# A change to a kernel

A Trainium2 kernel in raw Bass. Each change is traced through the code before it is run; then its result is given, and at the end why.

## The inputs

From the reference program:

~~~python
kernel_name = 'mk_xattn_seq_d4_seqx_r4_3f62eb'
~~~

The reference program's inputs, by name, type and shape:

~~~text
x: float32 [8, 512, 256]
ctx_768: float32 [8, 64, 192]
L0_xattn_Wq1: float32 [256, 1024]
L0_xattn_Wk1: float32 [256, 1024]
L0_xattn_Wv1: float32 [256, 1024]
L0_xattn_Wo1: float32 [1024, 256]
L0_xattn_bo1: float32 [256]
L0_xattn_Wq2: float32 [256, 1024]
L0_xattn_Wk2: float32 [192, 1024]
L0_xattn_Wv2: float32 [192, 1024]
L0_xattn_Wo2: float32 [1024, 256]
L0_xattn_bo2: float32 [256]
L0_xattn_Wp: float32 [256, 2048]
L0_xattn_bp: float32 [2048]
L0_xattn_W2: float32 [1024, 256]
L0_xattn_b2: float32 [256]
L0_xattn_g1: float32 [256]
L0_xattn_be1: float32 [256]
L0_xattn_g2: float32 [256]
L0_xattn_be2: float32 [256]
L0_xattn_g3: float32 [256]
L0_xattn_be3: float32 [256]
L1_xattn_pre_w1: float32 [192, 256]
L1_xattn_pre_w2: float32 [256, 256]
L1_xattn_norm_w: float32 [4, 256]
L1_xattn_in_proj_w: float32 [4, 1024, 256]
L1_xattn_conv_w: float32 [4, 512, 4]
L1_xattn_conv_b: float32 [4, 512]
L1_xattn_x_proj_w: float32 [4, 48, 512]
L1_xattn_dt_proj_w: float32 [4, 512, 16]
L1_xattn_dt_proj_b: float32 [4, 512]
L1_xattn_A_log: float32 [4, 512, 16]
L1_xattn_D_param: float32 [4, 512]
L1_xattn_out_proj_w: float32 [4, 256, 512]
L1_xattn_final_norm_w: float32 [256]
L2_xattn_ln1_w: float32 [256]
L2_xattn_ln1_b: float32 [256]
L2_xattn_ln2_w: float32 [192]
L2_xattn_ln2_b: float32 [192]
L2_xattn_ln3_w: float32 [256]
L2_xattn_ln3_b: float32 [256]
L2_xattn_Wq: float32 [256, 256]
L2_xattn_Wkv: float32 [192, 512]
L2_xattn_Wproj: float32 [256, 256]
L2_xattn_bproj: float32 [256]
L2_xattn_W1: float32 [256, 1024]
L2_xattn_b1: float32 [1024]
L2_xattn_W2: float32 [1024, 256]
L2_xattn_b2: float32 [256]
L3_xattn_Wq: float32 [256, 256]
L3_xattn_bq: float32 [256]
L3_xattn_Wk: float32 [256, 192]
L3_xattn_bk: float32 [256]
L3_xattn_Wv: float32 [256, 192]
L3_xattn_bv: float32 [256]
L3_xattn_Wd: float32 [256, 256]
L3_xattn_bd: float32 [256]
L3_xattn_g_q: float32 [256]
L3_xattn_be_q: float32 [256]
L3_xattn_g_kv: float32 [192]
L3_xattn_be_kv: float32 [192]
~~~

## The kernel

This version passes the check below. Parts that the changes do not touch are left out, as marked.

~~~python
from contextlib import ExitStack
import concourse.bass as bass
from concourse import mybir
F32 = mybir.dt.float32
ALU = mybir.AluOpType
ACT = mybir.ActivationFunctionType
AX = mybir.AxisListType
P = 128
B, T, D, DC = 8, 512, 256, 192
PRE, S1 = 64, 576
KD = D // P
M = 64
# ... lines 13 to 16 left out
LAYERS, DI, DS, DTR, TAPS = 4, 512, 16, 16, 4
# ... lines 18 to 34 left out
        self.before, self.n = 0, n
# ... lines 36 to 40 left out
        self.before, self.n = i * share + start, 0
class Core:
    def __init__(self, nc, ctx, dram):
        self.nc, self.ctx, self.dram, self.taken = nc, ctx, dram, []
        sb = lambda name, shape: ctx.enter_context(nc.sbuf_tensor(name, shape, F32))
        self.X = sb("X", [P, KD, B, S1])
        self.C = sb("C", [P, 2, B * M])
# ... lines 48 to 53 left out
        self.banks = ctx.enter_context(nc.psum_tensor("banks", [P, 8, 512], F32))
# ... lines 55 to 63 left out
    def sem(self, name):
        self.taken.append(self.nc.alloc_semaphore(name=name))
# ... lines 66 to 123 left out
        last = e.tensor_tensor(centred[0:r, k, :], ap, core.lane_v[0:r, 0:N], ALU.subtract)
# ... lines 125 to 129 left out
        last = e.scalar_tensor_tensor(out=out[0:r, k, :], in0=centred[0:r, k, :], scalar=core.v(g, k)[0:r, :],
                                      in1=std[0:r, :], op0=ALU.mult, op1=ALU.mult)
# ... lines 132 to 135 left out
        last = e.activation(squared[0:r, k, :], centred[0:r, k, :], ACT.Square)
    last.then_inc(nm.squared, 1)
def norm_root_act(e, core, nm, ln, S, n, std, N):
# ... lines 139 to 142 left out
    e.activation(std, lane, ACT.Exp, scale=-0.5).then_inc(ln.s_free, 1)
# ... lines 144 to 147 left out
        last = e.activation(out[0:r, k, :], out[0:r, k, :], ACT.Identity, bias=core.v(be, k)[0:r, :])
# ... lines 149 to 155 left out
    norm_scale_dve(e, core, nm, ln, S(), [r for r, _ in x], centred, std, out, g)
# ... lines 157 to 164 left out
UNITS = 2
LAG = 2
PAIRS = H0 // 2
def self_attention(core):
# ... lines 169 to 200 left out
    with core.nc.Block() as block:
        @block.sync
        def _(e):
# ... lines 204 to 210 left out
            e.dma_start(core.C[:, 0, :], d["ctxT"][0:P]).then_inc(core.loaded, 16)
            for r in (0, DC - P):
                e.dma_start(core.C[r:r + DC - P, 1, :], d["ctxT"][P:DC]).then_inc(core.loaded, 16)
            load_weights(e, core, 1, [(0, d["L0_xattn_Wq2"]), (2048, d["L0_xattn_Wk2"]), (4096, d["L0_xattn_Wv2"]),
                                      (6144, d["L0_xattn_Wo2"])])
            for at, n in ((2048, "Wk2"), (4096, "Wv2")):
                e.dma_start(core.weights[1][DC - P:2 * (DC - P), at + INNER:at + 2 * INNER], d[f"L0_xattn_{n}"][P:DC, :]).then_inc(core.w_loaded[1], 16)
# ... lines 218 to 328 left out
        def _(e):
# ... lines 330 to 338 left out
            def body(b, more):
                V.round(b, V_SHARE, V_BEGIN)
                for m in range(0, 8, 2):
                    e.wait_ge(ln.v_full, V(1))
                    e.tensor_scalar(q[:, m, :], core.lane_v, DH0 ** -0.5, None, ALU.mult).then_inc(ln.v_free, 1)
# ... lines 344 to 359 left out
                def reciprocal(h, u):
                    slot = 2 * (h % 2) + u
                    e.wait_ge(exp_done, b * (H0 * UNITS) + (h * UNITS + u + 1))
                    e.reciprocal(rsum[:, slot, :], sums[:, slot, :]).then_inc(rsum_ready, 1)
# ... lines 364 to 404 left out
        def _(e):
# ... lines 406 to 410 left out
            def take_key(m):
                e.wait_ge(ln.s_full, S(1))
                e.activation(k_[:, m, :], core.lane_s, ACT.Copy).then_inc(ln.s_free, 1)
                S.add()
            def take_mixed(p):
                e.wait_ge(ln.s_full, S(1))
                e.activation(q[:, p, :], core.lane_s, ACT.Copy).then_inc(ln.s_free, 1)
# ... lines 418 to 420 left out
            def body(b, more):
                S.round(b, S_SHARE, S_BEGIN)
                for m in range(1, 8, 2):
                    e.wait_ge(ln.s_full, S(1))
                    e.activation(q[:, m, :], core.lane_s, ACT.Copy, scale=DH0 ** -0.5).then_inc(ln.s_free, 1)
# ... lines 426 to 428 left out
                def take_turned(g, u):
                    t = 2 * (g % 2) + u
                    e.wait_ge(t_full, b * (4 * H0) + (4 * g + 2 * u + 2))
                    e.activation(probsT[:, 1, :, t * P:(t + 1) * P],
                                 core.banks[:, 5, :].rearrange("p (k q) -> p k q", k=4), ACT.Copy).then_inc(ts_free, 1)
                def exponential(h, u):
                    slot = 2 * (h % 2) + u
# ... lines 436 to 441 left out
                for h in range(H0 + LAG):
# ... lines 443 to 453 left out
                    if h in VALUES_AT:
                        for t in VALUES_AT[h]:
                            e.wait_ge(ln.s_full, S(1))
                            e.activation(v_[:, t, 512:1024], core.lane_s, ACT.Copy).then_inc(ln.s_free, 1)
# ... lines 458 to 463 left out
                    if more and g == VARIANCE_HEAD:
# ... lines 465 to 467 left out
                        e.activation(core.lane_s, core.lane_s, ACT.Exp, scale=-0.5).then_inc(nm.rstd, 1)
# ... lines 469 to 479 left out
        def _(e):
            for b in range(B):
                for n in range(H0 * UNITS):
                    slot = n % (2 * UNITS)
# ... lines 484 to 488 left out
def cross_attention_0(core):
# ... lines 490 to 523 left out
    banks = core.banks
# ... lines 525 to 534 left out
    S = in_turn([("var", 0)] + [(what, b + d) for b in range(B + 1) for what, d in (("var", 1), ("out1", -1)) if 0 <= b + d < B])
# ... lines 536 to 566 left out
    with core.nc.Block() as block:
# ... lines 568 to 596 left out
        def _(e):
            def scale(b):
                s_lane_read(e, ("var", b))
                own = normed[:, b % 2]
                e.tensor_tensor(own, own, std.unsqueeze(1).to_broadcast([P, KD, T]), ALU.mult).then_inc(nm.scaled, 1)
            scale(0)
            for n in range(TILES):
# ... lines 604 to 606 left out
                e.tensor_tensor(view, view, rowsum[:, t, :].unsqueeze(2).to_broadcast([P, heads, M]), ALU.mult).then_inc(p_ready, 1)
# ... lines 608 to 711 left out
        def _(e):
# ... lines 713 to 728 left out
            for i in range(FOLDED_K, MADE, 2):
                room(e, i)
                e.tensor_scalar(destination(i), source(i), width ** -0.5, None, ALU.mult).then_inc(copied[0], 1)
# ... lines 732 to 755 left out
        def _(e):
# ... lines 757 to 759 left out
            def root(b):
# ... lines 761 to 763 left out
                e.activation(std, lane_s, ACT.Exp, scale=-0.5).then_inc(ln.s_free, 1)
# ... lines 765 to 777 left out
            for i in range(1, FOLDED_K, 2):
                room(e, i)
                e.activation(destination(i), source(i), ACT.Copy).then_inc(copied[1], 1)
# ... lines 781 to 784 left out
            for i in range(FOLDED_K + 1, MADE, 2):
                room(e, i)
                e.activation(destination(i), source(i), ACT.Copy, scale=width ** -0.5).then_inc(copied[1], 1)
            for n in range(TILES + BEHIND_T):
                b, t = divmod(n, QT)
                if n < TILES:
                    e.wait_ge(shifted, n + 1)
                    e.activation(probs[:, t, :], probs[:, t, :], ACT.Exp).then_inc(exp_done, 1)
# ... lines 793 to 804 left out
def feed_forward(core, name, side, w1, w2, norm, b1, b2, gated, prefetch, beside=None, opening=None):
# ... lines 806 to 821 left out
    bank = lambda i: core.banks[:, 2 * groups[i][0] + nth(i) % 2, :]
    MEAN_AT, VARIANCE_AT = len(groups) // 4, len(groups) // 2
    before = lambda lane, i: sum(which == lane for which, _ in groups[:i])
# ... lines 825 to 828 left out
    with core.nc.Block() as block:
# ... lines 830 to 887 left out
        def _(e):
# ... lines 889 to 894 left out
            def body(b, more):
                V.round(b, V_SHARE, 1)
                S.round(b, S_SHARE, 1)
                for i, (which, m) in enumerate(groups):
# ... lines 899 to 906 left out
                    if gated:
                        e.wait_ge(ln.s_free, S())
                        e.scalar_tensor_tensor(out=hidden[:, m, :], in0=bank(i), scalar=core.v(b1, m), in1=gate[:, m % 2, :],
                                               op0=ALU.add, op1=ALU.mult).then_inc(ln.v_free, 1)
# ... lines 911 to 959 left out
class Prepend:
    def __init__(self, core, hidden):
        self.core, self.hidden = core, hidden
        self.hidden_full, self.gated = core.sem("pre_hidden_full"), core.sem("pre_gated")
        self.out_full, self.kept = core.sem("pre_out_full"), core.sem("pre_kept")
        self.w1, self.w2 = wview(core, 0, 6144, 2, D), wview(core, 0, 6656, 2, D)
    def project(self, e):
        core = self.core
        for m in range(KD):
            for k, r in enumerate(CROWS):
                mm = e.matmul(core.banks[:, m, :], self.w1[0:r, k, m * P:(m + 1) * P], core.C[0:r, k, :], start=(k == 0), stop=(k == 1))
            mm.then_inc(self.hidden_full, 1)
        e.wait_ge(self.gated, KD)
# ... lines 973 to 976 left out
        e.wait_ge(self.kept, KD)
    def gate(self, e):
        for m in range(KD):
            e.wait_ge(self.hidden_full, m + 1)
            e.activation(self.hidden[:, m, :], self.core.banks[:, m, :], ACT.Silu).then_inc(self.gated, 1)
    def keep(self, e):
        for m in range(KD):
            e.wait_ge(self.out_full, m + 1)
            e.tensor_copy(self.core.X[:, m, :, 0:PRE], self.core.banks[:, 2 + m, :].rearrange("p (b t) -> p b t", b=B)).then_inc(self.kept, 1)
def feed_forward_0(core):
    d = core.dram
    feed_forward(core, "ff0", 0, wview(core, 0, 0, 2, 2048), wview(core, 0, 4096, 8, D), ("g3", "be3"), "bp", "b2_0", True,
                 lambda e: load_mamba(e, core), lambda e: fold_taps(e, core), Prepend)
class Second:
    def __init__(self, core):
        name = "cross2"
        _, at = core.area(0, 4 * KD * T)
        self.context, at = core.area(at, 2, B * M)
        self.ctx_squared, at = core.area(at, 2, B * M)
        self.ctx_std, at = core.area(at, B * M)
        self.k_all, at = core.area(at, KD, B * M)
        self.v_all, at = core.area(at, B // 2, D)
        self.kblk, at = core.area(at, 2, KD, 8 * M)
# ... lines 1000 to 1024 left out
def bring_keys(e, two, b):
    for h in range(8):
        e.dma_start(two.kblk[HW2 * h:HW2 * h + HW2, b % 2, :, h * M:h * M + M],
                    two.k_all[HW2 * h:HW2 * h + HW2, :, b * M:(b + 1) * M]).then_inc(two.keys_in[b % 2], 16)
def bring_values(e, two, b):
    for h in range(2):
        own, f = slice(h * M, h * M + M), h * HW2
        e.dma_start(two.vblk[own, b % 2, :, f:f + HW2], two.v_heads[b % 2 * M:b % 2 * M + M, b // 2, :, f:f + HW2]) \
            .then_inc(two.values_in[b % 2], 16)
def cross_attention_2(core):
# ... lines 1035 to 1045 left out
    probs, at = core.area(at, QT, heads * M)
# ... lines 1047 to 1058 left out
    banks = core.banks
# ... lines 1060 to 1069 left out
    S = in_turn([("var", 0), ("query", 0)] + [
        (what, b + d) for b in range(B + 1) for what, d in (("var", 1), ("mix", -1), ("query", 1)) if 0 <= b + d < B and (what, b + d) != ("var", 0)] + [("out1", B - 1)])
# ... lines 1072 to 1083 left out
    with core.nc.Block() as block:
        @block.sync
        def _(e):
# ... lines 1087 to 1092 left out
            load_weights(e, core, 0, [(2048, core.dram["L2_xattn_W1"]), (4096, core.dram["L2_xattn_W2"])])
# ... lines 1094 to 1100 left out
        def _(e):
            def scale(b):
                s_lane_read(e, ("var", b))
                e.tensor_tensor(normed, centred[:, b % 2], std.unsqueeze(1).to_broadcast([P, KD, T]), ALU.mult).then_inc(nm.scaled, 1)
            scale(0)
            for n in range(TILES):
                b, t = divmod(n, QT)
                if b + 1 < B and t == 0:
                    scale(b + 1)
                view = groups(probs[:, t, :])
                e.wait_ge(rsum_ready, n + 1)
                e.tensor_tensor(view, view, rowsum[:, t, :].unsqueeze(2).to_broadcast([P, heads, M]), ALU.mult).then_inc(p_ready, 1)
# ... lines 1113 to 1202 left out
        def _(e):
# ... lines 1204 to 1216 left out
            for n in range(TILES + BEHIND_T):
                b, t = divmod(n, QT)
                if n < TILES:
# ... lines 1220 to 1224 left out
                    e.tensor_tensor(groups(probs[:, t, :]), groups(scores_of(n)), rowmax[:, t, :].unsqueeze(2).to_broadcast([P, heads, M]),
# ... lines 1226 to 1243 left out
        def _(e):
# ... lines 1245 to 1247 left out
            def root(b):
# ... lines 1249 to 1251 left out
                e.activation(std, lane_s, ACT.Exp, scale=-0.5).then_inc(ln.s_free, 1)
            def affine(b):
                e.wait_ge(nm.scaled, b + 1)
                for k in range(KD):
                    last = e.activation(normed[:, k, :], normed[:, k, :], ACT.Identity, scale=core.v("l1w", k), bias=core.v("l1b", k))
                last.then_inc(nm.ready, 1)
            def take_query(b):
                v_lane_full(e, ("query", b))
                e.activation(q[:, 0, :], lane_v, ACT.Copy, scale=width ** -0.5).then_inc(ln.v_free, 1)
                s_lane_full(e, ("query", b))
                e.activation(q[:, 1, :], lane_s, ACT.Copy, scale=width ** -0.5).then_inc(ln.s_free, 1)
            def take_mixed(b):
                v_lane_full(e, ("mix", b))
                e.activation(mixed[:, 0, :], lane_v, ACT.Copy).then_inc(ln.v_free, 1)
                s_lane_full(e, ("mix", b))
                e.activation(mixed[:, 1, :], lane_s, ACT.Copy).then_inc(ln.s_free, 1)
# ... lines 1268 to 1273 left out
            for n in range(TILES + BEHIND_T):
                b, t = divmod(n, QT)
                if n < TILES:
                    e.wait_ge(shifted, n + 1)
                    e.activation(probs[:, t, :], probs[:, t, :], ACT.Exp).then_inc(exp_done, 1)
# ... lines 1279 to 1284 left out
                if n >= BEHIND_T:
                    s = (n - BEHIND_T) % QT
                    e.wait_ge(t_full, n - BEHIND_T + 1)
                    e.activation(probsT[:, :, s * P:(s + 1) * P], banks[:, 4:6, :].rearrange("p a (c q) -> p (a c) q", c=4), ACT.Copy) \
# ... lines 1289 to 1297 left out
def load_second(e, core):
    d = core.dram
    kv = d["L2_xattn_Wkv"]
    load_weights(e, core, 0, [(512, kv[:, 0:D]), (1024, kv[:, D:2 * D]), (0, d["L2_xattn_Wq"]), (1536, d["L2_xattn_Wproj"])])
    core.second.w_count = core.w_count[0]
def load_last(e, core):
    d = core.dram
    load_weights(e, core, 1, [(0, d["L3_Wq"]), (512, d["L3_Wk"]), (1024, d["L3_Wv"]), (1536, d["L3_Wd"])])
def last_attention(core):
# ... lines 1307 to 1312 left out
    probs, at = core.area(at, 2, QT, 2 * M)
# ... lines 1314 to 1316 left out
    banks = core.banks
# ... lines 1318 to 1326 left out
    with core.nc.Block() as block:
# ... lines 1328 to 1341 left out
        def _(e):
# ... lines 1343 to 1350 left out
            def scores(p):
                if p >= 2:
                    e.wait_ge(added, 4 * (p - 1))
                for i in range(2):
                    b = 2 * p + i
                    e.wait_ge(centred_ready, b + 1)
                    for t in range(QT):
                        c = (2 * t + i) * M
                        for k in range(KD):
                            mm = e.matmul(banks[:, p % 2, c:c + M], centred[:, b % 4, k, t * P:(t + 1) * P],
                                          kqg[:, k, b * M:(b + 1) * M], start=(k == 0), stop=(k == KD - 1))
# ... lines 1362 to 1377 left out
            def mix(p):
                e.wait_ge(t_copied, p + 1)
                for i in range(4):
                    f, r = i // 2, M * (i % 2)
                    e.matmul(o_bank(p, i), vo[r:r + M, p, f * P:(f + 1) * P], probsT[r:r + M, :], start=True, stop=True).then_inc(o_full, 1)
# ... lines 1383 to 1391 left out
        def _(e):
# ... lines 1393 to 1398 left out
            def shift(p):
                groups = lambda a: a.rearrange("p (g m) -> p g m", m=M)
                spread = lambda a: a.unsqueeze(2).to_broadcast([P, 8, M])
# ... lines 1402 to 1406 left out
                e.tensor_tensor(groups(own), groups(banks[:, p % 2, :]), spread(rstd[:, p % 2, :]), ALU.mult).then_inc(soft, 1)
                e.wait_ge(soft, soft_at(p, "scaled"))
                e.tensor_tensor(probs[:, p % 2], probs[:, p % 2], offset[:, p, :].unsqueeze(1).to_broadcast([P, QT, 2 * M]), ALU.add) \
# ... lines 1410 to 1414 left out
            def normalise(p):
                own = probs[:, p % 2].rearrange("p t (g m) -> p (t g) m", m=M)
# ... lines 1417 to 1421 left out
                e.tensor_tensor(own, own, rowsum.unsqueeze(2).to_broadcast([P, 8, M]), ALU.mult).then_inc(soft, 1)
# ... lines 1423 to 1438 left out
        def _(e):
# ... lines 1440 to 1444 left out
            def root(p):
# ... lines 1446 to 1449 left out
                e.activation(rstd[:, p % 2, :], lane, ACT.Exp, scale=-0.5).then_inc(rooted, 1)
# ... lines 1451 to 1454 left out
            for p in range(pairs):
                own = probs[:, p % 2]
                e.wait_ge(soft, soft_at(p, "shifted"))
                e.activation(own, own, ACT.Exp).then_inc(exp_done, 1)
# ... lines 1459 to 1465 left out
                e.activation(probsT, banks[:, 3, :], ACT.Copy).then_inc(t_copied, 1)
TC = 512
CHUNKS = B * S1 // TC
STEPS = LAYERS * CHUNKS
BODIES = 2 * CHUNKS
UN = 64
PAIRS_N = UN // 2
GROUPS = DI // 64
SP_ = DS // 2
BY_POOL = ((0, 5), (0, 3, 6), (0, 4), (0, 2, 4))
NQ = sum(len(a) for a in BY_POOL)
ND = PAIRS_N - NQ
RING, BEHIND = 6, 3
# ... lines 1479 to 1493 left out
def vec_from(core, layer, first, last):
    return layer_of(core.dram["layer_vec"], layer)[:, LW[first][0]:LW[last][0] + LW[last][1]]
# ... lines 1496 to 1501 left out
def load_raw(e, core, layer):
    rows = core.dram["conv_rows"][layer]
    e.dma_start(fold_part(core, layer, TAPS - 1), core.dram["in_w"][layer].rearrange("(k p) n -> p k n", p=P)[:, :, 0:DI]) \
# ... lines 1505 to 1508 left out
def fold_taps(e, core):
    for layer in range(LAYERS):
        raw, taps = fold_part(core, layer, TAPS - 1), [fold_part(core, layer, j) for j in range(TAPS - 1)]
        e.wait_ge(core.taps_raw[layer % 2], RAW_LOAD * (layer // 2 + 1))
        for tap in taps:
            e.tensor_tensor(tap[:, 1, :], raw[:, 1, :], tap[:, 0, :], ALU.mult).then_inc(core.taps_folded, 1)
        e.wait_ge(core.taps_folded, layer * 7 + 3)
        for tap in taps:
            e.tensor_tensor(tap[:, 0, :], raw[:, 0, :], tap[:, 0, :], ALU.mult).then_inc(core.taps_folded, 1)
        e.wait_ge(core.taps_folded, layer * 7 + 6)
        e.tensor_tensor(raw, raw, fold_row(core, layer).unsqueeze(1).to_broadcast([P, KD, DI]), ALU.mult).then_inc(core.taps_folded, 1)
# ... lines 1520 to 1526 left out
def load_z(e, core, layer):
    e.dma_start(part(core, ZW_AT, KD, DI), tiled(core.dram["in_w"], layer)[:, :, DI:]).then_inc(core.z_loaded, 16)
def load_middle(e, core, layer):
    e.dma_start(part(core, XW_AT, KI, 48), tiled(core.dram["x_w"], layer)).then_inc(core.middle_loaded, 16)
    e.dma_start(core.weights[1][0:DTR, DTW_AT:DTW_AT + DI], layer_of(core.dram["dt_w"], layer)).then_inc(core.middle_loaded, 16)
    e.dma_start(layer_vec(core, "dt_b", "A_log"), vec_from(core, layer, "dt_b", "A_log")).then_inc(core.middle_loaded, 16)
def load_out(e, core, layer):
    e.dma_start(part(core, OUT_AT, KI, D), tiled(core.dram["out_w"], layer)).then_inc(core.out_loaded, 16)
# ... lines 1535 to 1537 left out
    core.first_loaded, core.middle_loaded = core.sem("first_loaded"), core.sem("middle_loaded")
    core.out_loaded, core.z_loaded = core.sem("out_loaded"), core.sem("z_loaded")
    core.taps_raw = [core.sem("taps_raw0"), core.sem("taps_raw1")]
    core.taps_folded, core.taps_stored = core.sem("taps_folded"), core.sem("taps_stored")
    core.taps = core.nc.dram_tensor("mamba_taps", (LAYERS, P, TAPS * KD * DI), F32, kind="Internal").ap()
# ... lines 1543 to 1554 left out
def val(N, per, off):
    l, j = N
    return l * (BODIES * per) + (j * per + off)
def table(*names):
    return {name: i for i, name in enumerate(names)}
LANE_V = table("E3", "C", "H1", "H2", "F0", "E1")
LANE_S = table("B0", "G", "H0", "H3", "E0", "E2")
LANE_Y = table("B1", "F2", "F1", "F3")
BEFORE_V, BEFORE_S = table("C", "E1"), table("E0", "E2")
V_BASE, S_BASE = len(BEFORE_V) + len(LANE_V), len(BEFORE_S) + len(LANE_S)
def v_at(N, name):
    return BEFORE_V[name] + 1 if N[1] == -2 else val(N, len(LANE_V), V_BASE + LANE_V[name] + 1)
def s_at(N, name):
    return BEFORE_S[name] + 1 if N[1] == -2 else val(N, len(LANE_S), S_BASE + LANE_S[name] + 1)
def v_before(N, name):
# ... lines 1570 to 1575 stand in the diff
    dt_rep, at = core.area(at, 2, 2, TC)
    u_rep, at = core.area(at, 2, 2, TC)
    x, at = core.area(at, 2, KI, TC)
    z, at = core.area(at, 2, KI, TC)
    dt, at = core.area(at, KI, TC)
    u, at = core.area(at, KI, TC)
    normed, at = core.area(at, 2, KD, TC + TAPS - 1)
    xdbl, at = core.area(at, TC)
    state, at = core.area(at, UN)
    decay, at = core.area(at, UN)
# ... lines 1586 to 1590 left out
    bc = core.weights[0][:, 0:SP_ * 2 * TC].rearrange("p (a c t) -> p a c t", a=SP_, c=2)
# ... lines 1592 to 1597 left out
    banks = core.banks
# ... lines 1599 to 1602 left out
    chunk = lambda c: X[:, :, (c % CHUNKS) * TC:(c % CHUNKS + 1) * TC]
    scratch = core.nc.dram_tensor("mamba_bc", (2, 2, DS, TC), F32, kind="Internal").ap()
    ln = Lanes(core, "mamba")
    S = lambda name: core.sem(f"mamba_{name}")
    set_up, cleared = S("set_up"), S("cleared")
    decay_exp, decay_ready, decay_set = S("decay_exp"), S("decay_ready"), S("decay_set")
    diag_ready = S("diag_ready")
    squared_ready, rstd, silu = S("squared"), S("rstd"), S("silu")
    bc_stored = S("bc_stored")
    bc_ready = [S(f"bc_ready{a}") for a in range(SP_ // 2)]
# ... lines 1613 to 1629 stand in the diff
    y_at = lambda N, name: val(N, len(LANE_Y), len(LANE_Y) + LANE_Y[name] + 1)
    y_free_at = lambda N, name: val(N, KI - 1, {"F3": 3, "F2": 4, "F1": 5}[name])
    early_at = lambda N, d=0: val(N, 1, 3 + d)
    u_done_at = lambda N, pair, d: val(N, KI, KI + 2 * pair + d)
    rep_at = lambda N, k: val(N, 256, 128 * (k // 2 + 1))
    previous = lambda N: (N[0], N[1] - 1)
    following = lambda N: (N[0], N[1] + 1)
    ring_pair = lambda n, j: ring[:, (n * PAIRS_N + j) % RING]
# ... lines 1638 to 1641 left out
    def project_x(e, m, half, c, lane, nb, full):
        p = reset_of(c)
        for j in ((3, 2), (1, 0))[half]:
            d = TAPS - 1 - j
            for a, b in ([(0, TC)] if p is None or d == 0 else [(0, p), (p + d, TC)] if p else [(d, TC)]):
                for k in range(KD):
                    mm = e.matmul(lane[:, a:b], conv_w[j][:, k, m * P:(m + 1) * P], nb[:, k, a + j:b + j],
                                  start=(d == 0 and k == 0), stop=(j == 0 and b == TC and k == KD - 1))
# ... lines 1650 to 1663 left out
    def mean_pe(e, N, nb):
        e.wait_ge(ln.v_free, v_before(N, "C"))
# ... lines 1666 to 1669 left out
    def late_pe(e, N, j, c, xi, nb, gone):
# ... lines 1671 to 1675 left out
        if j == PE_B[1]:
            if N[1] >= 0:
                e.wait_ge(gated, gated_at(previous(N), KI - 1))
# ... lines 1679 to 1694 left out
        if j == G_AT[0]:
            e.wait_ge(ln.s_free, s_before(N, "G"))
            e.wait_ge(silu, val(N, 2, 4))
# ... lines 1698 to 1705 left out
        if j == PE_F[2]:
            if N[1] >= 0:
                e.wait_ge(gated, gated_at(N, 0))
            project_z(e, N, 2, ybank[0], nb).then_inc(y_full, 1)
        if j == PE_F[1]:
            if N[1] >= 0:
                e.wait_ge(gated, gated_at(N, 1))
# ... lines 1713 to 1718 left out
        if j == PE_F[3]:
            if N[1] >= 0:
                e.wait_ge(gated, gated_at(N, 2))
# ... lines 1722 to 1724 left out
    def early_pe(e, N, j, c, nb):
        if j == PE_C:
            mean_pe(e, N, nb)
        if j == E_AT[0][0]:
            e.wait_ge(ln.s_free, s_before(N, "E0"))
            e.wait_ge(ln.v_free, v_at(N, "C"))
# ... lines 1731 to 1753 left out
    def soft_plus(e, N, pair):
        if N[1] >= 0:
            for s in range(2):
                e.wait_ge(rep_in[s], rep_at(N, 2 * pair))
        ts, tv = ((0, 1), (3, 2))[pair]
        e.wait_ge(ln.s_full, s_at(N, f"H{ts}"))
# ... lines 1760 to 1775 stand in the diff
        xc = chunk(c + CHUNKS - 1)[:, m, :] if N[1] >= 0 else scrap[:, 18 + 2 * m:20 + 2 * m]
        if m == 0:
            e.wait_ge(ln.s_full, s_at(N, "B0"))
            e.activation(xc, lane_s if N[1] >= 0 else lane_s[:, 0:2], ACT.Copy).then_inc(ln.s_free, 1)
        else:
            e.wait_ge(y_full, y_at(N, "B1"))
            e.activation(xc, ybank[1] if N[1] >= 0 else ybank[1][:, 0:2], ACT.Copy).then_inc(y_added, 1)
    def late_act(e, N, n, i, c, xi, zi, zn):
        if i == F_OUT[3] and N[1] >= 0:
            e.wait_ge(y_full, y_at(previous(N), "F3"))
            e.activation(zn[:, 3, :], ybank[0], ACT.Copy).then_inc(y_free, 1)
        if i == E_OUT[1]:
            e.wait_ge(ln.v_full, v_at(previous(N), "E1"))
            e.activation(xi[:, 1, :], lane_v, ACT.Identity, bias=lv("conv_b", 1)).then_inc(ln.v_free, 1)
        if i == E_OUT[2]:
            e.wait_ge(ln.s_full, s_at(previous(N), "E2"))
# ... lines 1792 to 1795 left out
        if i == SILU_AT[1]:
            if N[1] >= 0:
                e.wait_ge(y_free, y_free_at(N, "F3"))
                e.wait_ge(ln.v_free, v_at(previous(N), "F0"))
# ... lines 1800 to 1803 left out
        if i == SILU_AT[0]:
            e.wait_ge(ln.v_free, v_at(N, "E3"))
            e.wait_ge(ln.s_free, s_at(previous(N), "E2"))
# ... lines 1807 to 1811 left out
        if i == G_OUT:
            e.wait_ge(ln.s_full, s_at(N, "G"))
            if N[1] >= 0:
                e.wait_ge(bc_stored, val(N, 16, 16))
            e.activation(xdbl[0:48, :], lane_s[0:48, :], ACT.Copy).then_inc(ln.s_free, 1)
# ... lines 1817 to 1821 left out
        if i == F_OUT[2]:
            e.wait_ge(y_full, y_at(N, "F2"))
            e.activation(zi[:, 2, :], ybank[0], ACT.Copy).then_inc(y_free, 1)
        if i == F_OUT[1]:
            e.wait_ge(y_full, y_at(N, "F1"))
            e.activation(zi[:, 1, :], ybank[1], ACT.Copy).then_inc(y_free, 1)
        if i == F_OUT[0]:
            e.wait_ge(ln.v_full, v_at(N, "F0"))
            e.activation(zi[:, 0, :], lane_v, ACT.Copy).then_inc(ln.v_free, 1)
    SQUARE_AT, RSTD_AT, SCALE_AT = 5, (21, 23), 26
    def early_act(e, N, i, c, xe, nb, nb_before):
        if i == SQUARE_AT:
            if N[1] != -2:
                e.activation(nb[:, :, 0:TAPS - 1], nb_before[:, :, TC:], ACT.Copy)
            e.activation(nb[:, :, TAPS - 1:], chunk(c + 2), ACT.Square).then_inc(squared_ready, 1)
        if i == RSTD_AT[0]:
            e.wait_ge(ln.v_full, v_at(N, "C"))
            e.activation(lane_v, lane_v, ACT.Ln, bias=core.eps[:]).then_inc(rstd, 1)
        if i == RSTD_AT[1]:
            e.wait_ge(rstd, val(N, 2, 5))
            e.activation(lane_v, lane_v, ACT.Exp, scale=-0.5).then_inc(rstd, 1)
# ... lines 1843 to 1845 left out
    def early_dve(e, N, i, c, nb):
        if i == SCALE_AT:
            e.wait_ge(rstd, val(N, 2, 6))
        if i in (SCALE_AT, SCALE_AT + 1):
            k = i - SCALE_AT
            last = e.scalar_tensor_tensor(out=nb[:, k, TAPS - 1:], in0=chunk(c + 2)[:, k, :], scalar=lv("norm", k), in1=lane_v,
                                          op0=ALU.mult, op1=ALU.mult)
            if k == 1:
                last.then_inc(ln.v_free, 1)
    def gate(e, N, k, zi):
        e.wait_ge(summed, summed_at(N, SP_ * (k + 1) - 1))
        if k == 0:
            e.wait_ge(silu, val(N, 2, 3))
# ... lines 1859 to 1865 stand in the diff
        e.activation(decay_next, layer_vec(core, "A_log", "A_log"), ACT.Exp).then_inc(decay_exp, 1)
    def bound_decay(e):
        e.tensor_tensor(decay_next, decay_next, tiny.to_broadcast([P, UN]), ALU.add).then_inc(decay_ready, 1)
    def times_x(e, N, pair, xi, c):
        e.wait_ge(ln.s_free, s_at(N, ("H0", "H3")[pair]))
        e.wait_ge(ln.v_free, v_at(N, ("H1", "H2")[pair]))
        at = slice(2 * pair, 2 * pair + 2)
        e.tensor_tensor(u[:, at, :], dt[:, at, :], xi[:, at, :], ALU.mult).then_inc(u_done, 1)
        e.wait_ge(u_done, u_done_at(N, pair, 1))
        p = reset_of(c)
        e.tensor_tensor(scrap[:, 12:14] if p is None else dt[:, at, p], far, core.one[:, 0:2], ALU.mult).then_inc(u_done, 1)
    def build_diag(e):
        e.tensor_tensor(diag, core.ident[:].unsqueeze(1).to_broadcast([P, KI, P]),
                        layer_vec(core, "D", "D").unsqueeze(2).to_broadcast([P, KI, P]), ALU.mult).then_inc(diag_ready, 1)
    def spread_dt(e, k):
        s = k % 2
        for h in range(2):
            for q in range(2):
                e.dma_start(dt_rep[64 * q:64 * q + 64, s, h, :], dt[64 * h:64 * h + 64, k, :]).then_inc(rep_in[s], 16)
    def spread_u(e, k):
        s = k % 2
        for h in range(2):
            for q in range(2):
                e.dma_start(u_rep[64 * q:64 * q + 64, s, h, :], u[64 * h:64 * h + 64, k, :]).then_inc(rep_in[s], 16)
    def store_bc(e, N, b):
        e.wait_ge(ln.s_free, s_at(N, "G"))
# ... lines 1892 to 1897 stand in the diff
            store_bc(e, (0, -1), 0)
            e.wait_ge(bc_stored, 16)
            for a in range(2):
                for q in range(2):
                    load_bc(e, (0, -1), a, q, 0)
            e.wait_ge(u_done, u_done_at((0, -1), 0, 2))
            spread_dt(e, 0)
            spread_u(e, 0)
            for a in range(2, SP_):
# ... lines 1907 to 1909 left out
            for l in range(LAYERS // 2):
                for j in range(BODIES):
                    N, c = (l, j), j % CHUNKS
                    layer = l * 2 + j // CHUNKS
                    after = (l * 2 + 2) % LAYERS if j >= CHUNKS else l * 2 + 1
# ... lines 1915 to 1920 stand in the diff
                    spread_dt(e, 2)
                    spread_u(e, 2)
                    if c == CHUNKS - 2:
                        load_first(e, core, after)
                    store_bc(e, N, (j + 1) % 2)
                    e.wait_ge(scanned, scanned_at(N, 31))
                    spread_dt(e, 3)
                    e.wait_ge(bc_stored, val(N, 16, 32))
# ... lines 1929 to 1933 left out
                    e.wait_ge(scanned, scanned_at(N, 47))
# ... lines 1935 to 1937 left out
                    for a in range(SP_):
                        pair = 3 * SP_ + a
                        if by_pool(pair):
                            e.wait_ge(prod_q, prod_q_at(N, pair))
                        else:
                            e.wait_ge(prod_d, prod_d_at(N, pair))
                        load_bc(e, N, a, 0, (j + 1) % 2)
                        load_bc(e, N, a, 1, (j + 1) % 2)
            for a in range(SP_ // 2):
# ... lines 1947 to 1952 stand in the diff
            e.wait_ge(core.out_loaded, OUT_LOAD * (LAYERS + 1))
        @block.tensor
        def _(e):
            e.wait_ge(set_up, SET_UP)
            e.wait_ge(core.first_loaded, FIRST_LOAD)
            for j in range(PAIRS_N):
# ... lines 1959 to 1962 left out
            for j in range(PAIRS_N):
# ... lines 1964 to 1967 left out
            for l in range(LAYERS // 2):
                for n in range(BODIES):
                    N, c = (l, n), n % CHUNKS
                    layer = l * 2 + n // CHUNKS
                    for j in range(PAIRS_N):
                        k, a = j // SP_, j % SP_
# ... lines 1974 to 1987 left out
                        if by_pool(j):
# ... lines 1989 to 1991 left out
                        for h in range(2):
                            mm = e.matmul(ybank[k % 2][64 * h:64 * h + 64, :], fold, ring_pair(n, j)[:, h, :], start=False, stop=(a == SP_ - 1))
                        mm.then_inc(summed, 1)
            N = (LAYERS // 2, 0)
            e.wait_ge(gated, gated_at(previous(N), KI - 1))
# ... lines 1997 to 2001 left out
        def _(e):
            e.memset(state, 0.0).then_inc(set_up, 1)
# ... lines 2004 to 2009 left out
            e.memset(scrap[:, 3:4], 0.0).then_inc(gated, 1)
# ... lines 2011 to 2017 left out
            for l in range(LAYERS // 2):
                for n in range(BODIES):
                    N, c = (l, n), n % CHUNKS
                    layer = l * 2 + n // CHUNKS
                    for i in range(UN):
                        j, h = i // 2, i % 2
                        k, a = j // SP_, j % SP_
# ... lines 2025 to 2027 left out
                        for f in range(KI - 1):
                            if i == 16 * (f + 1) + 7:
                                gate(e, N, f, z[:, n % 2])
                        if i == 7:
                            gate(e, previous(N), KI - 1, z[:, (n + 1) % 2])
# ... lines 2033 to 2039 stand in the diff
                            times_c(e, N, n, j - 1, 1)
                        if h == 1 and not by_pool(j):
                            e.wait_ge(scanned, scanned_at(N, i - 1))
                            times_c(e, N, n, j, 0)
                        if h == 1 and j == PAIRS_N - 1 and not by_pool(j):
                            e.wait_ge(scanned, scanned_at(N, i))
                            times_c(e, N, n, j, 1)
            N = (LAYERS // 2, 0)
            gate(e, previous(N), KI - 1, z[:, (BODIES - 1) % 2])
            for m in range(KD):
                e.wait_ge((ln.s_full, ln.v_full)[m], (s_at(previous(N), "E2"), v_at(previous(N), "E1"))[m] + 1)
# ... lines 2051 to 2053 left out
        def _(e):
# ... lines 2055 to 2063 left out
            for l in range(LAYERS // 2):
                for n in range(BODIES):
                    N, c = (l, n), n % CHUNKS
                    layer = l * 2 + n // CHUNKS
                    if c == 0:
                        e.wait_ge(da_full, da_full_at(previous(N), UN - 1))
                        e.wait_ge(decay_ready, layer + 1)
                        e.activation(decay, decay_next, ACT.Copy, scale=-1.0).then_inc(decay_set, 1)
                        e.wait_ge(decay_set, layer + 1)
                    for i in range(UN):
                        j, h = i // 2, i % 2
                        k, a = j // SP_, j % SP_
# ... lines 2076 to 2084 stand in the diff
                            e.wait_ge(core.first_loaded, layer * FIRST_LOAD + 2 * FIRST_LOAD)
                        late_act(e, N, n, i, c, x[:, (n + 1) % 2], z[:, (n + 1) % 2], z[:, n % 2])
                        early_act(e, N, i, c, x[:, n % 2], normed[:, n % 2], normed[:, (n + 1) % 2])
                        if c == CHUNKS - 1 and i == 41:
                            next_decay_act(e)
        @block.gpsimd
        def _(e):
# ... lines 2092 to 2100 left out
            for l in range(LAYERS // 2):
                for n in range(BODIES):
                    N, c = (l, n), n % CHUNKS
                    layer = l * 2 + n // CHUNKS
                    for j in range(PAIRS_N):
                        k, a = j // SP_, j % SP_
                        if k == 0:
                            e.wait_ge(bc_ready[a // 2], val(N, 64, 64))
                        if a == 0:
                            e.wait_ge(rep_in[k % 2], rep_at(N, k))
                        e.wait_ge(summed, val(N, PAIRS_N, j + 1))
                        e.tensor_tensor(ring_pair(n, j), u_rep[:, k % 2], bc[:, a, 0, :].unsqueeze(1).to_broadcast([P, 2, TC]), ALU.mult) \
                            .then_inc(fed, 1)
                        q = j - BEHIND
                        if q >= 0 and by_pool(q):
                            e.wait_ge(kept, prod_q_at(N, q))
                            e.tensor_tensor(ring_pair(n, q), ring_pair(n, q), bc[:, q % SP_, 1, :].unsqueeze(1).to_broadcast([P, 2, TC]), ALU.mult) \
# ... lines 2118 to 2127 left out
def final_norm(core):
    two, last = Second(core), Third(core)
    core.second, core.third = two, last
# ... lines 2131 to 2135 left out
    banks = core.banks
    with core.nc.Block() as block:
# ... lines 2138 to 2146 left out
        def _(e):
# ... lines 2148 to 2154 left out
            for k, r in CTX_ROWS:
                mm = e.matmul(banks[:, 0, :], core.mean_c[0:r, :], core.C[0:r, k, :], start=(k == 0), stop=(k == 1))
# ... lines 2157 to 2223 left out
        def _(e):
            def root(b):
# ... lines 2226 to 2230 left out
                e.activation(lane(b), lane(b), ACT.Exp, scale=-0.5).then_inc(rooted, 1)
# ... lines 2232 to 2243 left out
            e.activation(two.ctx_std, banks[:, 1, :], ACT.Exp, scale=-0.5).then_inc(two.ctx_act, 1)
# ... lines 2245 to 2255 left out
            e.activation(two.k_all[:, 1, :], banks[:, 3, :], ACT.Copy).then_inc(two.copied[1], 1)
# ... lines 2257 to 2261 left out
            e.activation(two.v_all[:, 2:4, :], banks[:, 5, :].rearrange("p (a n) -> p a n", a=2), ACT.Copy).then_inc(two.copied[1], 1)
            root(6)
            e.wait_ge(last.made, MADE["v1"])
            e.activation(last.vT[:, 1, :], banks[:, 3, :], ACT.Copy).then_inc(last.act, 1)
            root(7)
            for m in range(KD):
                e.wait_ge(last.made, MADE["q0"] + m)
                e.activation(last.kq[:, m, :], banks[:, m, :], ACT.Copy).then_inc(last.act, 1)
            e.wait_ge(last.made, MADE["o1"])
            e.activation(last.vo[:, 2:4, :], banks[:, 5, :].rearrange("p (a n) -> p a n", a=2), ACT.Copy).then_inc(last.act, 1)
        @block.vector
        def _(e):
            def scale(b):
                e.wait_ge(rooted, b + 1)
                for k in range(KD):
                    x = core.X[:, k, b, PRE:S1]
                    done = e.scalar_tensor_tensor(out=x, in0=x, scalar=core.v("final", k), in1=lane(b), op0=ALU.mult, op1=ALU.mult)
                done.then_inc(scaled, 1)
            e.wait_ge(two.ctx_full, 1)
            for k, r in CTX_ROWS:
                done = e.tensor_tensor(two.context[0:r, k, :], core.C[0:r, k, :], banks[0:r, 0, :], ALU.subtract)
            done.then_inc(two.ctx_dve, 1)
            ones = core.one[:, 0:1].to_broadcast([P, P])
            for k in range(KD):
                e.tensor_scalar(last.beq_rep[:, k, :], ones, core.v("beq", k), None, ALU.mult)
                e.tensor_scalar(last.bq_rep[:, k, :], ones, core.v("bq", k), None, ALU.mult)
            scale(0)
            scale(1)
            e.wait_ge(two.ctx_act, 3)
            e.wait_ge(two.ctx_dve, 1)
            for to, gain, ready in ((last.context, "gkv", last.dve), (two.context, "l2w", two.ctx_dve)):
                for k, r in CTX_ROWS:
                    done = e.scalar_tensor_tensor(out=to[0:r, k, :], in0=two.context[0:r, k, :], scalar=core.v(gain, k)[0:r, :],
                                                  in1=two.ctx_std[0:r, :], op0=ALU.mult, op1=ALU.mult)
                done.then_inc(ready, 1)
            scale(2)
            scale(3)
            e.wait_ge(two.kv_full, 1)
            e.tensor_copy(two.k_all[:, 0, :], banks[:, 2, :]).then_inc(two.copied[0], 1)
            scale(4)
# ... lines 2302 to 2305 left out
            scale(5)
            e.wait_ge(last.made, MADE["v0"])
            e.tensor_copy(last.vT[:, 0, :], banks[:, 2, :]).then_inc(last.dve, 1)
            scale(6)
            scale(7)
            for m in range(KD):
                e.wait_ge(last.act, MADE_ACT["q0"] + m)
                e.tensor_scalar(last.kqg[:, m, :], last.kq[:, m, :], core.v("gq", m), None, ALU.mult).then_inc(last.dve, 1)
# ... lines 2314 to 2321 left out
def start(core):
    d = core.dram
    c_ready = core.const_ready
    with core.nc.Block() as block:
# ... lines 2326 to 2331 left out
        def _(e):
            e.memset(core.mean_d[:], 1.0 / D).then_inc(c_ready, 1)
            e.memset(core.mean_c[:], 1.0 / DC).then_inc(c_ready, 1)
# ... lines 2335 to 2342 left out
def build(nc, dram, out):
    with ExitStack() as ctx:
        core = Core(nc, ctx, dram)
        core.out = out
        start(core)
        for stage in STAGES:
            first = len(core.taken)
            stage(core)
            if stage is mamba:
                core.release(first)
def layouts(i):
    import numpy as np
    cols = lambda a, w=P: np.asarray(a).reshape(-1, w).T
    def tall(a):
        return np.concatenate([np.asarray(a), np.zeros(2 * P - DC, np.float32)]).reshape(2, P).T
# ... lines 2358 to 2360 left out
    layer_parts = {
        "norm": per_layer(g("L1_xattn_norm_w")[..., None]), "conv_b": per_layer(g("L1_xattn_conv_b")[..., None]),
        "dt_b": per_layer(g("L1_xattn_dt_proj_b")[..., None]),
        "D": per_layer(g("L1_xattn_D_param")[..., None]), "A_log": g("L1_xattn_A_log").reshape(LAYERS, GROUPS, 64, SP_, 2).transpose(0, 4, 2, 1, 3).reshape(LAYERS, P, -1),
# ... lines 2365 to 2377 left out
    a = {
        "xT": g("x").transpose(2, 0, 1), "ctxT": g("ctx_768").transpose(2, 0, 1).reshape(DC, B * M),
# ... lines 2380 to 2391 left out
def kernel(**inputs):
# ... lines 2393 to 2396 left out
    dram = {n: nc.dram_tensor(f"in_{n}", a.shape, F32, kind="ExternalInput").ap() for n, a in arrays.items()}
    out = nc.dram_tensor("out_T", (D, B, T), F32, kind="ExternalOutput").ap()
    build(nc, dram, out)
    r = run_bass_kernel_spmd(nc, [{f"in_{n}": a for n, a in arrays.items()}], core_ids=[0])
    return r.results[0]["out_T"].transpose(1, 2, 0)
~~~

## The check

Each version is built for the chip and then run in the instruction-level simulator with its race detector on. The run must end, and the outputs must be finite and agree with the reference within bounds. A version can fail by a data race, a semaphore race, a deadlock, NaN or inf, wrong values, a read of memory that it has not written, or a refusal by the build. The simulator fills memory that was never written with NaN and refuses most reads of bytes that still belong to an earlier tile. The race detector takes semaphore waits and drains, with what follows from them, as order. Queue order serves between TensorE's matmuls and transposes, except in the row-tile case below; on another engine it does not order a compute instruction's write after an earlier compute instruction's read, whatever the distance. It also counts as data races, when nothing orders them, two engines on one PSUM bank and 32-partition quadrant, reads included; two matmuls from different row tiles of one tiling mode into one bank and quadrant; and two Pool instructions in which different Q7 cores both read or both write the same 16 partitions, the cores being counted from each operand's start partition. A wait on an engine's compute instruction covers its earlier compute instructions. Most reads of SBUF or PSUM bytes last written under another tensor's name are refused, padding included.

## Change 1, to the kernel above

~~~diff
--- before.py
+++ after.py
@@ -1570,6 +1570,15 @@
     return BEFORE_V[name] if N[1] == -2 else val(N, len(LANE_V), V_BASE + LANE_V[name])
 def s_before(N, name):
     return BEFORE_S[name] if N[1] == -2 else val(N, len(LANE_S), S_BASE + LANE_S[name])
+def decay_slots():
+    slot, earlier, last = [], [], [None, None, None]
+    for g in range(STEPS * PAIRS_N):
+        slots = range(3) if g < (STEPS - 1) * PAIRS_N else range(2)
+        s = min(slots, key=lambda t: -1 if last[t] is None else last[t])
+        slot.append(s)
+        earlier.append(last[s])
+        last[s] = g
+    return slot, earlier
 def mamba(core):
     at = 0
     ring, at = core.area(at, RING, 2, TC)
@@ -1613,17 +1622,22 @@
     u_done, kept, saved = S("u_done"), S("kept"), S("saved")
     rep_in = [S("rep_in0"), S("rep_in1")]
     da_full, fed, scanned, prod_d, prod_q, summed = S("da_full"), S("fed"), S("scanned"), S("prod_d"), S("prod_q"), S("summed")
-    gated = S("gated")
+    gated, context_back = S("gated"), S("context_back")
     y_full, y_free, y_added = S("y_full"), S("y_free"), S("y_added")
     by_pool = lambda j: j % SP_ in BY_POOL[j // SP_]
     d_index = lambda j: sum(not by_pool(i) for i in range(j))
     q_index = lambda j: sum(by_pool(i) for i in range(j))
-    slot_of = lambda i: 2 * (i // 2 % 2) + i % 2
+    slot, earlier = decay_slots()
+    decays = [banks[:, 0:2, :], banks[:, 2:4, :], core.C[:]]
+    pair_at = lambda N, j: val(N, PAIRS_N, j)
+    decay_pair = lambda N, j: decays[slot[pair_at(N, j)]]
+    step_of = lambda g: (0, g // PAIRS_N)
+    last_in_c = max(g for g in range(STEPS * PAIRS_N) if slot[g] == 2)
     da_full_at = lambda N, i: val(N, UN, i + 1)
     fed_at = lambda N, j: val(N, PAIRS_N, j + 2)
     scanned_at = lambda N, i: val(N, UN, i + 1)
     prod_d_at = lambda N, j: val(N, ND, d_index(j) + 3)
-    saved_at = lambda N, j: val(N, ND, d_index(j) + 3)
+    saved_at = lambda N, j: val(N, ND, d_index(j) + 1)
     prod_q_at = lambda N, j: val(N, NQ, q_index(j) + 1)
     summed_at = lambda N, j: val(N, PAIRS_N, j + RING + 1)
     gated_at = lambda N, k: val(N, KI, k + 3)
@@ -1760,16 +1774,23 @@
         e.activation(dt[:, ts, :], lane_s, ACT.Softplus, bias=lv("dt_b", ts)).then_inc(ln.s_free, 1)
         e.wait_ge(ln.v_full, v_at(N, f"H{tv}"))
         e.activation(dt[:, tv, :], lane_v, ACT.Softplus, bias=lv("dt_b", tv)).then_inc(ln.v_free, 1)
-    def slots_free(e, N, n, j):
-        M, j = (N, j - 2) if j >= 2 else (previous(N), PAIRS_N + j - 2)
-        m = n if M[1] == N[1] else n - 1
-        if N[1] >= 0 and by_pool(j):
+    def keep_state(e, g):
+        M, j = step_of(g), g % PAIRS_N
+        if by_pool(j):
             e.wait_ge(scanned, scanned_at(M, 2 * j + 1))
-            e.activation(state[:, 2 * j:2 * j + 2], ring_pair(m, j)[:, :, TC - 1], ACT.Copy).then_inc(kept, 1)
-        elif N[1] >= 0:
-            s = slot_of(2 * j)
+            e.activation(state[:, 2 * j:2 * j + 2], ring_pair(M[1], j)[:, :, TC - 1], ACT.Copy).then_inc(kept, 1)
+        else:
             e.wait_ge(prod_d, prod_d_at(M, j))
-            e.activation(state[:, 2 * j:2 * j + 2], banks[:, s:s + 2, TC - 1], ACT.Copy).then_inc(saved, 1)
+            e.activation(state[:, 2 * j:2 * j + 2], decay_pair(M, j)[:, :, TC - 1], ACT.Copy).then_inc(saved, 1)
+    def slots_free(e, N, j):
+        g = earlier[pair_at(N, j)]
+        if g is None:
+            return
+        before = earlier[pair_at(N, j) - 1]
+        for m in range(0 if before is None else before + 1, g + 1):
+            keep_state(e, m)
+        M, j = step_of(g), g % PAIRS_N
+        if not by_pool(j):
             e.wait_ge(saved, saved_at(M, j))
     RESIDUAL = (19, 18)
     def residual(e, N, m, c):
@@ -1859,7 +1880,7 @@
         e.tensor_tensor(zi[:, k, :], ybank[k % 2], zi[:, k, :], ALU.mult).then_inc(gated, 1)
     def times_c(e, N, n, j, h):
         i = 2 * j + h
-        last = e.tensor_tensor(ring_pair(n, j)[:, h, :], banks[:, slot_of(i), :], bc[:, j % SP_, 1, :], ALU.mult)
+        last = e.tensor_tensor(ring_pair(n, j)[:, h, :], decay_pair(N, j)[:, h, :], bc[:, j % SP_, 1, :], ALU.mult)
         if h == 1:
             last.then_inc(prod_d, 1)
     def next_decay_act(e):
@@ -1892,6 +1913,12 @@
         e.dma_start(scratch[b].rearrange("c s t -> (c s) t"), xdbl[DTR:DTR + 2 * DS, :]).then_inc(bc_stored, 16)
     def load_bc(e, N, a, q, b):
         e.dma_start(bc[64 * q:64 * q + 64, a, :, :], scratch[b][:, 2 * a + q, :].partition_broadcast(64)).then_inc(bc_ready[a // 2], 16)
+    def reload_context(e):
+        M, j = step_of(last_in_c), last_in_c % PAIRS_N
+        e.wait_ge(saved, saved_at(M, j)) if not by_pool(j) else e.wait_ge(scanned, scanned_at(M, 2 * j + 1))
+        e.dma_start(core.C[:, 0, :], core.dram["ctxT"][0:P]).then_inc(context_back, 16)
+        for r in (0, DC - P):
+            e.dma_start(core.C[r:r + DC - P, 1, :], core.dram["ctxT"][P:DC]).then_inc(context_back, 16)
     with core.nc.Block() as block:
         @block.sync
         def _(e):
@@ -1915,6 +1942,8 @@
                     e.wait_ge(summed, summed_at(previous(N), PAIRS_N - 1))
                     spread_dt(e, 1)
                     spread_u(e, 1)
+                    if pair_at(N, 0) == (STEPS - 1) * PAIRS_N:
+                        reload_context(e)
                     if c == CHUNKS - 1:
                         load_z(e, core, after)
                     e.wait_ge(scanned, scanned_at(N, 15))
@@ -1947,6 +1976,7 @@
                 e.wait_ge(bc_ready[a], 64 * (STEPS + 1))
             e.wait_ge(rep_in[0], 128 * (2 * STEPS + 1))
             e.wait_ge(rep_in[1], 128 * 2 * STEPS)
+            e.wait_ge(context_back, 48)
             e.wait_ge(core.first_loaded, FIRST_LOAD * (LAYERS + 1))
             e.wait_ge(core.z_loaded, Z_LOAD * (LAYERS + 1))
             e.wait_ge(core.middle_loaded, MIDDLE_LOAD * (LAYERS + 1))
@@ -2033,7 +2063,7 @@
                         if h == 0:
                             e.wait_ge(fed, fed_at(N, j))
                         e.wait_ge(da_full, da_full_at(N, i))
-                        da, ub = banks[:, slot_of(i), :], ring_pair(n, j)[:, h, :]
+                        da, ub = decay_pair(N, j)[:, h, :], ring_pair(n, j)[:, h, :]
                         e.tensor_tensor_scan(ub if by_pool(j) else da, da, ub, state[:, i:i + 1], ALU.mult, ALU.add).then_inc(scanned, 1)
                         if h == 0 and j > 0 and not by_pool(j - 1):
                             e.wait_ge(scanned, scanned_at(N, i - 1))
@@ -2076,9 +2106,9 @@
                         if i % 16 == 0:
                             e.wait_ge(rep_in[k % 2], rep_at(N, k))
                         if h == 0:
-                            slots_free(e, N, n, j)
+                            slots_free(e, N, j)
                         f = (2 * k + h) * SP_ + a
-                        e.activation(banks[:, slot_of(i), :], dt_rep[:, k % 2, h, :], ACT.Exp, scale=decay[:, f:f + 1]).then_inc(da_full, 1)
+                        e.activation(decay_pair(N, j)[:, h, :], dt_rep[:, k % 2, h, :], ACT.Exp, scale=decay[:, f:f + 1]).then_inc(da_full, 1)
                         if c == CHUNKS - 1 and i == H_OUT[0]:
                             e.wait_ge(core.middle_loaded, layer * MIDDLE_LOAD + 2 * MIDDLE_LOAD)
                         if c == CHUNKS - 2 and i == E_OUT[0]:
~~~

### Trace

1. The diff, in order.
- `decay_slots` is new: a Python table giving each global pair g = 0..1151 a slot 0, 1 or 2, and the pair that held the slot before.
- `context_back` is a new semaphore. `slot_of` goes; `decays` holds banks 0:2, banks 2:4 and `core.C[:]`. `saved_at` offset changes from 3 to 1.
- `slots_free` is split: `keep_state` copies the final scan column into `state`; `slots_free` then waits.
- `times_c`, the scan and the ACT exponential address `decay_pair`.
- `reload_context` DMAs `ctxT` back into C in the last step; the sync tail waits `context_back` 48.

2. Slot table. CHUNKS = 8·576/512 = 9, STEPS = 36, PAIRS_N = 32, so g runs to 1151 and the last step begins at 1120. All three `last` are None at first, so g=0,1,2 take slots 0,1,2 and then g%3 with earlier = g-3. 1117 takes slot 1, 1118 slot 2, 1119 slot 0. At 1120 only slots 0 and 1 remain: slot 1 is older, earlier = 1117. 1121 takes slot 0, earlier 1119. 1122 takes slot 1, earlier 1120. So `last_in_c` = 1118.

3. Is any pair's state skipped or kept twice? g=3: `before` = earlier[2] = None, range(0,1) keeps 0. g=4: before 0, keeps 1. g=1120: before = earlier[1119] = 1116, keeps 1117. g=1121: before = 1117, keeps 1118 and 1119. g=1122: keeps 1120. g=1151 keeps 1149. Only 1150 and 1151 are not kept, and no later step reads their state. Every pair is kept once, in ascending order.

4. Do the indices agree across `l`? `step_of(g)` gives (0, 0..35), and `val` with l=0 gives the same number as l=1, j-18, since `val` is l·18·per + j·per + off. `ring_pair(M[1], j)` uses (n·32+j)%6; 18·32 = 576 is a multiple of 6, so global and local n name the same ring entry.

5. The `saved` count. The old code saved pairs 30 and 31 of the step before step 0, two increments, hence the offset 3. `slots_free` now returns at `if g is None`, so the first non-pool pair brings `saved` to 1, which is d_index+1. Only ACT increments it, in pair order. `kept` never counted those two pairs, because 30%8=6 and 31%8=7 are not in (0,2,4); `prod_q_at` with +1 still matches. `prod_d_at` keeps +3, and the DVE prelude is not changed. State columns 60:64 are now supplied by `e.memset(state, 0.0)` alone, which covers them.

6. Can the first exponentials, which no longer wait for `prod_d` or `saved`, collide with the DVE prelude in banks 0 to 3? Those prelude lines are left out. ACT still waits at i=0 for `rep_in[0]` at 128. The sync engine issues those DMAs after `u_done_at((0,-1), 0, 2)`, which Pool's prelude `times_x` increments. The printed memsets stand at the head of the DVE program, and they write no bank.

7. Slot reuse on an ordinary trip, g with earlier g-3. If pair g-3 is by pool, its scan reads the slot and writes the ring; `keep_state` waits `scanned` at 2j+1, so both reads are done. Otherwise the scan writes the slot and two `times_c` read it; ACT waits `prod_d`, copies column 511, and `e.wait_ge(saved, saved_at(M, j))` orders its own read before its write. At 1121 that wait is for 1119 (j=31, non-pool). No bank is touched by two engines unordered: h=0 and h=1 lie in separate banks, and the two pairs in PSUM use disjoint pairs of banks.

8. Does the longer lag deadlock? Exponential g needs `prod_d` of g-3. That `times_c` follows the scan of g-2, h=0, whose exponential is already issued. Pool at j feeds j first, then waits `kept` for j-3; ACT keeps j-3 before exponential j, needing only scan j-3. For the last pool pair, 28, Pool waits at j=31 and ACT keeps it there. In the last step it is kept earlier, at 30. Feed j needs `summed` of j-6, whose pool product came at Pool iteration j-3. The chain always points backward.

9. State order. The copy into `state` waits for the scan that reads the old value. The next step's scan of that pair waits `da_full` of an exponential ACT issues about 29 pairs later, which covers the copy.

10. C as scan operand. C is `[P, 2, 512]` F32, the same shape as two banks. `tensor_tensor_scan` now has two SBUF inputs; the Trainium skill warns of a hang when such inputs start in different quadrants. C, the ring and `bc` all start at partition 0. In `times_c` both inputs may now be in SBUF, also legal; shared-port contention with Pool is only time. The scan output is read after `e.wait_ge(scanned, ...)`, which the skill requires for same-engine read after write.

11. Who else uses C? `Prepend.project` reads it in an earlier block, and `final_norm` reads it after mamba. Apart from `reload_context`, printed mamba lines use it only as a slot. Names: the bytes are always written and read under the tensor "C".

12. `reload_context` runs in sync at l=1, j=17, where `pair_at(N, 0)` = 576+544 = 1120. 1118%32 = 30 is not by pool, so it waits `saved_at((0,34), 30)`. ACT makes that increment at 1121, i=2 of the last step, after `prod_d` of 1118. That covers exponential, scan, both products and the copy. Could sync's wait block ACT? k=0 was spread in the previous step and k=1 was issued just above; exponential 1120 needs nothing later from sync. The three DMAs fill C[:,0], C[0:64,1] and C[64:128,1], as the load in self_attention does. 3·16 = 48 matches the wait, and no partial value of `context_back` is waited on.

13. ACT may now run one pair further ahead. Do its other writes lose an order? `dt` waits `rep_in`, `xdbl` waits `bc_stored`, x, z and residual copies wait on PE fullness that follows the PE reads in its order. The square at i=5 overwrites `normed[n % 2]`, last read by PE's z projections of the previous body; the `F_OUT[3]` wait on `y_full` F3 orders it if F_OUT[3] is at most 5. That constant is left out. The old slot wait at i=4 reached only `summed` of pair 26 through the feed, and F3 waits for the gate at i=55 (pair 27), so the old wait does not look like what ordered it.

14. Weighing. No fault is found on printed lines. One more semaphore is taken, and its total cannot be formed. The riskiest new access is the DMA into C while the last step runs; the `saved` wait on pair 1118 closes it. The residual doubts are hidden orders in steps 6 and 13. The forecast is a pass.

Verdict before the run: it passes the check (chance of passing: 86 in 100).

### Result

The version passed the check. It also gave the right result on a Trainium2 chip.

## Why change 1 passed

A near version failed with a data race:

~~~text
PsumBankConflict: PSUM bank conflict (core 0): Activation READ(banks) and the earlier DVE READ(banks) both use PSUM bank 2, partitions 0-31, and nothing orders them: the earlier instruction is DVE instruction #1280 and engine Activation is only synchronized with DVE instructions through #1279.
Prior Instruction I-22771 : DVE TensorTensor wait:S[mamba_scanned]>=3 out=[dt.float32@work_set+1024:[[25728, 128], [1, 512]]] in=[dt.float32@banks_set+1024:[[4096, 128], [1, 512]], dt.float32@weights0_set+1536:[[8192, 128], [1, 512]]] op=AluOpType.mult 
[cut]
~~~

From that version to this one:

~~~diff
--- before.py
+++ after.py
@@ -1629,5 +1629,5 @@
     q_index = lambda j: sum(by_pool(i) for i in range(j))
     slot, earlier = decay_slots()
-    decays = [banks[:, 0:2, :], banks[:, 2:4, :], core.C]
+    decays = [banks[:, 0:2, :], banks[:, 2:4, :], core.C[:]]
     pair_at = lambda N, j: val(N, PAIRS_N, j)
     decay_pair = lambda N, j: decays[slot[pair_at(N, j)]]
@@ -1777,8 +1777,9 @@
     def keep_state(e, g):
         M, j = step_of(g), g % PAIRS_N
-        e.wait_ge(scanned, scanned_at(M, 2 * j + 1))
         if by_pool(j):
+            e.wait_ge(scanned, scanned_at(M, 2 * j + 1))
             e.activation(state[:, 2 * j:2 * j + 2], ring_pair(M[1], j)[:, :, TC - 1], ACT.Copy).then_inc(kept, 1)
         else:
+            e.wait_ge(prod_d, prod_d_at(M, j))
             e.activation(state[:, 2 * j:2 * j + 2], decay_pair(M, j)[:, :, TC - 1], ACT.Copy).then_inc(saved, 1)
     def slots_free(e, N, j):
@@ -1791,5 +1792,4 @@
         M, j = step_of(g), g % PAIRS_N
         if not by_pool(j):
-            e.wait_ge(prod_d, prod_d_at(M, j))
             e.wait_ge(saved, saved_at(M, j))
     RESIDUAL = (19, 18)
~~~

The easiest place to break is ACT's copy of a finished state out of a PSUM decay slot. On a non-pool pair, DVE reads the same banks in `times_c`, and two engines reading one bank and quadrant count as a conflict. `e.wait_ge(prod_d, prod_d_at(M, j))` in `keep_state` prevents it: `prod_d` rises on the h=1 product, and a wait on that instruction covers the h=0 product before it.

The near version waited there only for `scanned` and placed the `prod_d` wait in `slots_free`, after the copy. Its message shows a DVE product that waits `mamba_scanned` >= 3 and reads bank 2 with `weights0_set+1536`. That is pair 1, h=0: slot 1, and `bc[:, 1, 1, :]`. DVE issues it after the scan of i=3, so `scanned` >= 4 does not cover #1280. ACT is synchronised only through #1279, likely that scan. The ACT instruction is cut; it is likely `keep_state(1)`.

The kernel before the change waited `prod_d` before its copy, in the `elif` branch. The rule is in the message and the check; the Trainium skill's PSUM page also counts reads against reads as a collision on trn2. The slot's later overwrite was guarded in both versions.

The trace in hindsight. The forecast was right. Step 7 decided it: "ACT waits `prod_d`, copies column 511" is the very order that the near version lacked, though the step does not spell out that two reads alone would conflict.

The recount agrees: slots at 1117 to 1122, `last_in_c` 1118, 576+544 = 1120, 29 pairs of lag, 48 for the reload.

Step 6 rested on the left-out DVE prelude, and step 13 on the unprinted `F_OUT`; the pass shows no race there in the simulator. The semaphore total left open in step 14 fits, since the version was built.

To carry over. When a copy out of a PSUM slot is moved into a helper, check that the wait before the copy covers the other engine's last read of that bank, not only its last write; a wait placed before the overwrite comes too late.
